# A change to a kernel

A Trainium2 kernel in raw Bass. Each change is traced through the code before it is run; then its result is given, and at the end why.

## The inputs

From the reference program:

~~~python
kernel_name = 'mk_adaln_attn_ffn_d2_seqx_r8_b4e510'
~~~

The reference program's inputs, by name, type and shape:

~~~text
x: float32 [4, 256, 256]
fside_BxSxS_0: float32 [4, 256, 256]
cond_512: float32 [4, 64]
L0_cond_w: float32 [256]
L0_cond_u: float32 [256]
L0_attn_Wq: float32 [256, 256]
L0_attn_bq: float32 [256]
L0_attn_Wk: float32 [256, 256]
L0_attn_bk: float32 [256]
L0_attn_Wv: float32 [256, 256]
L0_attn_bv: float32 [256]
L0_attn_Wo: float32 [256, 256]
L0_attn_bo: float32 [256]
L0_cond2_w: float32 [256]
L0_cond2_u: float32 [256]
L0_ffn_weight: bfloat16 [256, 256]
L1_cond_w: float32 [256]
L1_cond_u: float32 [256]
L1_attn_w_project: float32 [768, 256]
L1_attn_w_out: float32 [256, 256]
L1_cond2_w: float32 [256]
L1_cond2_u: float32 [256]
L1_ffn_wg_router: float32 [32, 256]
L1_ffn_w_gate: float32 [32, 256, 176]
L1_ffn_w_up: float32 [32, 256, 176]
L1_ffn_w_down: float32 [32, 176, 256]
L1_ffn_ws_gate: float32 [256, 352]
L1_ffn_ws_up: float32 [256, 352]
L1_ffn_ws_down: float32 [352, 256]
~~~

## The kernel

This version passes the check below. Parts that the changes do not touch are left out, as marked.

~~~python
from contextlib import ExitStack
import concourse.bass as bass
from concourse import mybir
P = 128
F32 = mybir.dt.float32
F32R = mybir.dt.float32r
BF16 = mybir.dt.bfloat16
I32 = mybir.dt.int32
U32 = mybir.dt.uint32
ACT = mybir.ActivationFunctionType
ALU = mybir.AluOpType
AX = mybir.AxisListType
B, T, C, TD = 4, 256, 256, 64
TOK = B * T
NC = C // P
NT = TOK // P
HEADS, HD = 16, 16
# ... lines 18 to 26 stand in the diff
E, TOPK, F, FS = 32, 6, 176, 352
CAP = 2 * (TOK * TOPK // E)
CT = CAP // P
GT = T // P
GROUPS = NT // GT
ROWS = E * CAP
GU = 3 * P
FR = F - P
FH = P // 2
FST = -(-FS // P)
RINGE = 4
LEFT = C
WEIGHTS = C + 1
RW = C + 1 + E
E4M3_MAX = 448.0
V_W, V_U = 0, CONDS * NC
V_BQ, V_BK = 2 * CONDS * NC, 2 * CONDS * NC + NC
V_BO, V_BV = V_BK + NC, V_BK + 2 * NC
V_MASK = V_BV + NC
V_N = V_MASK + 2
def build(nc, A, out):
    ctx = ExitStack()
    with ctx:
        def sb(name, shape, dt=F32):
            return ctx.enter_context(nc.sbuf_tensor(name, shape, dt))
# ... lines 52 to 54 left out
        def sem(name):
            if name not in sems:
                sems[name] = ctx.enter_context(nc.semaphore(name))
            return sems[name]
        x = sb("x", [P, NC, TOK])
        side = sb("side", [P, NC, TOK])
# ... lines 61 to 67 stand in the diff
        half_tf = sb("half_tf", [P, B])
        neg_out_tf = sb("neg_out_tf", [P, B])
# ... lines 70 to 72 left out
        decay_p = sb("decay_p", [P, CONDS * NC, B])
        decay_m = sb("decay_m", [P, CONDS * NC, B])
# ... lines 75 to 95 stand in the diff
        PJ = ps("PJ", [P, 512])
        OB = ps("OB", [P, 512])
# ... lines 98 to 130 left out
        y_token = sb("y_token", [P, RINGE, CT], U32)
        sg = sb("sg", [P, 2, 512])
# ... lines 133 to 139 stand in the diff
        nd = sb_early("nd", [P, 2, NC, T])
        rden = sb_early("rden", [P, 2, NC, T])
        wq = [sb_early(f"wq{l}", [P, NC, C]) for l in range(2)]
        wk = [sb_early(f"wk{l}", [P, NC, C]) for l in range(2)]
        wv = [sb_early(f"wv{l}", [P, NC, C]) for l in range(2)]
        wo = [sb_early(f"wo{l}", [P, NC, C]) for l in range(2)]
# ... lines 146 to 150 left out
        def over(t, lo, *shape):
            names = "abcd"[:len(t.shape) - 1]
            flat = t[tuple([slice(None)] * len(t.shape))].rearrange(f"p {' '.join(names)} -> p ({' '.join(names)})")
            n = 1
            for d in shape:
                n *= d
            names = "abcd"[:len(shape)]
            return flat[:, lo:lo + n].rearrange(f"p ({' '.join(names)}) -> p {' '.join(names)}",
                                                **dict(zip(names, shape)))
        w8f = over(c_all, 0, NC, C)
# ... lines 161 to 169 stand in the diff
        xe_rows = nc.dram_tensor("xe_rows", [ROWS, RW], F32).ap()
        odd_out = nc.dram_tensor("odd_out", [TOK, C], F32).ap()
# ... lines 172 to 185 stand in the diff
            eng.sem_inc(sem(f"settled_{who}"), 1)
        def fast(ap):
            return ap.bitcast(F32R)
        def tok(b):
# ... lines 190 to 195 stand in the diff
            return ek[:, kv, bass.ds(b, 1), :, :].rearrange("p b c t -> p (b c t)")
        @block.sync
        def _(eng):
            eng.dma_start(vec[:, :], A["vec"]).then_inc(sem("vec_in"), 16)
            eng.dma_start(cond[:, :, :], A["cond"].rearrange("(o b) t -> o b t", o=1).broadcast_to([P, B, TD])).then_inc(sem("cond_in"), 16)
# ... lines 201 to 204 left out
            eng.dma_start(ident[:, :], A["ident"]).then_inc(sem("const_in"), 16)
            eng.dma_start(ident_b[:, :], A["ident_b"]).then_inc(sem("const_in"), 16)
            eng.dma_start(causal_b[:, :], A["causal"]).then_inc(sem("const_in"), 16)
# ... lines 208 to 249 left out
            eng.wait_ge(sem("added_0"), 16 * CT * (E // 2))
# ... lines 251 to 257 stand in the diff
            eng.memset(decay_t[:, :, NC * T:NC * T + 1], 0.0).then_inc(sem("inner_made"), 1)
            def bonus(b, n, buf):
                eng.wait_ge(sem("bonus_exp"), n + 1)
# ... lines 261 to 263 left out
            def numerator(n, buf):
                eng.wait_ge(sem("bonus_made"), n + 1)
                if not (isinstance(n, int) and n == 0):
                    eng.wait_ge(sem("ratio_made"), n)
                eng.wait_ge(sem("backward"), 2 * n + 2)
# ... lines 269 to 282 stand in the diff
            eng.wait_ge(sem("amax_w"), 1)
# ... lines 284 to 303 stand in the diff
               .then_inc(sem("gmax_x"), 1)
            for b in range(B):
                eng.wait_ge(sem("y8_made"), b + 1)
                eng.tensor_tensor(x[:, :, tok(b)], x[:, :, tok(b)], y8[:, :, tok(b)], ALU.add).then_inc(sem("x_res_8"), 1)
# ... lines 308 to 317 left out
            def add(e, j, g):
# ... lines 319 to 338 left out
        def _(eng):
# ... lines 340 to 350 left out
            def spread_decay(i, b, n, buf):
                if not (isinstance(n, int) and n < 2):
                    eng.wait_ge(sem("backward"), 2 * (n - 1))
                for c in range(NC):
                    ins = eng.activation(decay_t[:, buf, c * T:(c + 1) * T], inner[:, :], ACT.Copy,
                                         scale=decay[:, i * NC + c, bass.ds(b, 1)])
                ins.then_inc(sem("decay_spread"), 1)
            def bonus_exp(i, b, n, buf):
                eng.wait_ge(sem("bonus_arg"), n + 1)
                for c in range(NC):
                    ins = eng.activation(eu[:, buf, 0, c, :], eu[:, buf, 1, c, :], ACT.Exp,
                                         bias=neg_ln_q[:, i * NC + c, bass.ds(b, 1)])
                ins.then_inc(sem("bonus_exp"), 1)
            def inverse(n):
                eng.wait_ge(sem("den_capped"), n + 1)
                eng.activation(rden[:, 1, :, :], rden[:, 0, :, :], ACT.Ln).then_inc(sem("den_ln"), 1)
                eng.wait_ge(sem("den_ln"), n + 1)
                eng.activation(rden[:, 1, :, :], rden[:, 1, :, :], ACT.Exp, scale=-1.0).then_inc(sem("den_inv"), 1)
# ... lines 369 to 372 left out
            eng.activation(neg_ln_q[:, :, :], decay_qg[:, :, :], ACT.Ln).then_inc(sem("ln_q"), 1)
            eng.wait_ge(sem("ln_q"), 1)
            eng.activation(den_cap[:, :, :], neg_ln_q[:, :, :], ACT.Exp, scale=-1.0).then_inc(sem("ln_q"), 1)
            eng.wait_ge(sem("ln_q_refined"), 4)
            bonus_exp(0, 0, 0, 0)
# ... lines 378 to 416 stand in the diff
            def sigmoid_x(L, b):
# ... lines 418 to 456 stand in the diff
            for b in range(B):
# ... lines 458 to 460 left out
            for b in range(B + 1):
                if b < B:
                    eng.wait_ge(sem("lin8_mm"), b + 1)
                    eng.activation(y8[:, :, tok(b)], S[:, b, :].rearrange("p (c t) -> p c t", c=NC), ACT.Copy,
                                   scale=scale_ab[:, 0:1]).then_inc(sem("y8_made"), 1)
                if b:
# ... lines 467 to 473 stand in the diff
                eng.activation(score[:, tiles, :], logit[:, tiles, :], ACT.Exp).then_inc(sem("score_exp"), 1)
                for t in range(q * GT, (q + 1) * GT):
                    eng.wait_ge(sem("x_tok_mm"), t + 1)
                    eng.activation(x_tok[:, t, 0:C], TB[:, t % 2, 0:C], ACT.Copy).then_inc(sem("x_tok_made"), 1)
            for n in range(TOK // 512 * FST):
                rows = slice(0, min(P, FS - n % FST * P))
# ... lines 480 to 518 left out
            group(E // RINGE - 1, False, True)
# ... lines 520 to 644 stand in the diff
                eng.wait_ge(sem("x8q_done"), b + 1)
# ... lines 646 to 773 left out
        def _(eng):
# ... lines 775 to 807 left out
                                       ALU.mult, ALU.add).then_inc(sem("forward"), 1)
                eng.wait_ge(sem("forward"), 2 * n + kv + 1)
# ... lines 810 to 817 left out
                                       ALU.mult, ALU.add).then_inc(sem("backward"), 1)
            def denominator(i, b, n, buf):
                eng.wait_ge(sem("backward"), 2 * n + 1)
                eng.wait_ge(sem("bonus_exp"), n + 1)
# ... lines 822 to 828 left out
            def refine(n):
                eng.wait_ge(sem("den_inv"), n + 1)
                eng.tensor_tensor(nd[:, 0, :, :], rden[:, 0, :, :], rden[:, 1, :, :], ALU.mult).then_inc(sem("newton"), 1)
                eng.wait_ge(sem("newton"), 2 * n + 1)
                eng.scalar_tensor_tensor(rden[:, 0, :, :], nd[:, 0, :, :], 2.0, rden[:, 1, :, :], ALU.subtract, ALU.mult)\
                   .then_inc(sem("newton"), 1)
# ... lines 835 to 841 stand in the diff
                eng.wait_ge(sem("newton"), 2 * n + 2)
                eng.scalar_tensor_tensor(rden[:, 1, :, :], sig[:, :, tok(b)], neg_out_tf[:, bass.ds(b, 1)],
                                         rden[:, 0, :, :], ALU.mult, ALU.mult).then_inc(sem("gated"), 1)
# ... lines 845 to 860 stand in the diff
            scan_forward(0, 0, 0, 0, 0)
            eng.wait_ge(sem("ln_q"), 2)
            eng.tensor_tensor(den_cap[:, :, :], den_cap[:, :, :], decay_qg[:, :, :], ALU.mult).then_inc(sem("ln_q_refined"), 1)
# ... lines 864 to 886 left out
            def condition(L, b):
                apply(c_all[:, :, tok(b)], 1 + 2 * L, b, ("c8_made", "c3_made")[L], f"sig_{L}", b + 1, 2 * B * (L + 1))
                if L == 0:
# ... lines 890 to 914 stand in the diff
                    bias = vec[:, V_BO + c:V_BO + c + 1] if L == 0 else 0.0
                    ins = eng.scalar_tensor_tensor(x[:, c, tok(b)], PJ[:, c * T:(c + 1) * T], bias,
                                                   x[:, c, tok(b)], ALU.add, ALU.add)
                ins.then_inc(sem(f"x_res_{L}"), 1)
# ... lines 919 to 927 left out
            def scale_of(j, gsem):
# ... lines 929 to 932 left out
                eng.reciprocal(inv8[:, j:j + 1], scale8[:, j:j + 1]).then_inc(sem("inv8"), 1)
                eng.wait_ge(sem("inv8"), 2 - j)
            def quantise_weight():
                scale_of(1, "gmax_w")
                eng.tensor_scalar(w8f[:, :, :], w8raw[:, :, :], inv8[:, 1:2], None, ALU.mult).then_inc(sem("w8q"), 1)
# ... lines 938 to 990 stand in the diff
            scale_of(0, "gmax_all")
            eng.tensor_tensor(scale_ab[:, :], scale8[:, 0:1], scale8[:, 1:2], ALU.mult).then_inc(sem("scale_ab"), 1)
            eng.wait_ge(sem("slots_zeroed"), 80)
            for b in range(B):
# ... lines 995 to 1001 stand in the diff
                return v.rearrange("p (t o) -> p t o", o=1).broadcast_to([P, GT, n])
# ... lines 1003 to 1137 left out
def layout(inputs):
# ... lines 1139 to 1145 left out
    vec = np.zeros((P, V_N), np.float32)
# ... lines 1147 to 1149 left out
    for at, n in ((V_BQ, "L0_attn_bq"), (V_BK, "L0_attn_bk"), (V_BO, "L0_attn_bo"), (V_BV, "L0_attn_bv")):
        vec[:, at:at + NC] = f32[n].reshape(NC, P).T
    for par in range(2):
        vec[(np.arange(P) // HD) % 2 == par, V_MASK + par] = HD ** -0.5
# ... lines 1154 to 1160 stand in the diff
        a[f"wq{l}"], a[f"wk{l}"], a[f"wv{l}"] = chunks(q.T), chunks(k.T), chunks(v.T)
        a[f"wo{l}"] = chunks(o.T)
# ... lines 1163 to 1168 left out
    wgu = np.zeros((E, C, GU), np.float32)
# ... lines 1170 to 1194 left out
~~~

## The check

Each version is built for the chip and then run in the instruction-level simulator with its race detector on. The run must end, and the outputs must be finite and agree with the reference within bounds. A version can fail by a data race, a semaphore race, a deadlock, NaN or inf, wrong values, a read of memory that it has not written, or a refusal by the build. The simulator fills memory that was never written with NaN and refuses most reads of bytes that still belong to an earlier tile.

## Change 1, to the kernel above

~~~diff
--- before.py
+++ after.py
@@ -18,9 +18,6 @@
 SLOT = 32
 HPT = P // SLOT
 QUADS = HEADS // HPT
-PAIRS = HEADS // 2
-RING = 4
-LAG = 3
 CONDS = 4
 HI, LO = 0, 1
 PRODUCTS = ((HI, HI), (HI, LO), (LO, HI))
@@ -61,7 +58,7 @@
         c_all = sb("c_all", [P, NC, TOK])
         sig = sb("sig", [P, NC, TOK])
         ek = sb("ek", [P, 2, B, NC, T])
-        ratio = sb("ratio", [P, CONDS, NC, TOK])
+        ratio = sb("ratio", [P, 2, NC, TOK])
         vec = sb("vec", [P, V_N])
         cond = sb("cond", [P, B, TD])
         tf = sb("tf", [P, B])
@@ -75,21 +72,25 @@
         decay_q = sb("decay_q", [P, CONDS * NC, B])
         ident = sb("ident", [P, P])
         ident_b = sb("ident_b", [P, P], BF16)
-        causal_b = sb("causal_b", [P, P], BF16)
+        causal_b = sb("causal_b", [P, 3 * P], BF16)
         decay_qg = sb("decay_qg", [P, CONDS * NC, B])
         inv_q = sb("inv_q", [P, CONDS * NC, B])
         neg_ln_q = sb("neg_ln_q", [P, CONDS * NC, B])
         den_cap = sb("den_cap", [P, CONDS * NC, B])
         inner = sb("inner", [P, T])
         decay_t = sb("decay_t", [P, 2, NC * T + 1])
-        cst = sb("cst", [P, NC, T])
-        q_sb = sb("q_sb", [P, QUADS, T])
-        k_sb = sb("k_sb", [P, NC, T])
-        v_sb = sb("v_sb", [P, T // P, HEADS, SLOT])
-        negmax = sb("negmax", [P, RING, 2, 2])
-        total = sb("total", [P, RING, 2, 2])
-        rtotal = sb("rtotal", [P, RING, 2, 2])
-        probT = sb("probT", [P, 2, 2, 3 * P])
+        cst = sb("cst", [P, 2, NC, T])
+        q_sb = sb("q_sb", [P, 2, QUADS, T])
+        k_sb = sb("k_sb", [P, 2, NC, T])
+        v_sb = sb("v_sb", [P, 2, T // P, HEADS, SLOT])
+        bq_masked = sb("bq_masked", [P, NC, 2])
+        negmax = sb("negmax", [P, 2, T // P, HPT, SLOT])
+        neg_rows = sb("neg_rows", [P, 2, T])
+        pick = sb("pick", [P, P])
+        ones_p = sb("ones_p", [P, 2, SLOT])
+        den_o = sb("den_o", [P, 2, T])
+        o_neg = sb("o_neg", [P, T])
+        hs = sb("hs", [P, FST, 512])
         o_sb = sb("o_sb", [P, NC, T])
         S = ps("S", [P, HPT, 512])
         TB = ps("TB", [P, 2, 512])
@@ -133,7 +134,7 @@
         early = ExitStack()
         def sb_early(name, shape, dt=F32):
             return early.enter_context(nc.sbuf_tensor(name, shape, dt))
-        prob = sb_early("prob", [P, RING, 2, 3 * P])
+        prob = sb_early("prob", [P, 2, HPT, 3 * P])
         eu = sb_early("eu", [P, 2, 2, NC, T])
         fwd = sb_early("fwd", [P, 2, NC, T])
         both = sb_early("both", [P, 2, NC, T])
@@ -161,9 +162,8 @@
         w8m = over(c_all, NC * C, NC, C)
         chosen = over(prob, 0, NT, TOPK, E)
         base = over(side, 0, NT, C)
-        hs = over(probT, 0, FST, 512)
         xg = over(ratio, 0, RINGE, CT, RW)
-        wgu = over(ratio, RINGE * CT * RW, RINGE, NC, GU)
+        wgu = over(ek, 0, RINGE, NC, GU)
         wd = over(x8m, 0, RINGE, 2, C)
         sil = over(ek, 3072, 2, CAP)
         ye_sb = over(sig, 0, 2, CT, C)
@@ -172,14 +172,13 @@
         block = ctx.enter_context(nc.Block())
         SPL = T // P
         HALVES = ((0, slice(0, P)), (1, slice(P, 3 * P)))
-        def ratios_of(L, b, last):
-            n = 1 + 2 * b + L * (2 * B)
-            if L == 0:
-                return ((1, b, n, 1), (2, 0, n + 1, 0)) if last else ((0, b + 1, n, 1), (1, b, n + 1, 0))
-            return ((3, b, n, 1),) if last else ((2, b + 1, n, 1), (3, b, n + 1, 0))
-        AT = (dict(spread=0, key=0, den=1, forward=2, backward=2, refine=3, done=3, bonus=1, num=2, inverse=2),
-              dict(spread=3, key=4, den=5, forward=6, backward=6, refine=7, done=7, bonus=5, num=6, inverse=6))
-        RESIDUAL_AT = 2
+        def ratio_of(L, b, u):
+            r = 2 * b + u // 2
+            if L and r == 2 * B - 1:
+                return None
+            i, bb = (0, r + 1) if r < B - 1 else (1, r - B + 1) if r < 2 * B - 1 else (2, 0)
+            n = 1 + r + 2 * B * L
+            return i + 2 * L, bb, n, n % 2
         Q_MIN, DEN_SCALE = 2.0 ** -33, 2.0 ** -24
         SCORING, PLACING = 13, 6
         def settle(eng, who):
@@ -190,6 +189,8 @@
             return bass.ds(b * T, T)
         def flat(ap):
             return ap.rearrange("p c t -> p (c t)")
+        def ratio_at(i, b):
+            return ratio[:, i // 2, :, tok(b)] if i % 2 else ratio[:, 1, :, tok(B - 1)]
         def by_batch(t):
             return t[:, :, T:].rearrange("p c (b t) -> p b c t", t=T)
         def ek_of(kv, b):
@@ -251,7 +252,17 @@
             eng.wait_ge(sem("merged"), 16)
         @block.gpsimd
         def _(eng):
-            eng.memset(v_sb[:, :, :, :], 0.0).then_inc(sem("v_zeroed"), 1)
+            eng.memset(v_sb[:, :, :, :, :], 0.0).then_inc(sem("v_zeroed"), 1)
+            eng.memset(negmax[:, :, :, :, :], 0.0).then_inc(sem("negmax_zeroed"), 1)
+            eng.memset(pick[:, :], 0.0).then_inc(sem("pick_made"), 1)
+            eng.memset(ones_p[:, :, :], 0.0).then_inc(sem("ones_p_made"), 1)
+            eng.wait_ge(sem("pick_made"), 1)
+            eng.wait_ge(sem("ones_p_made"), 1)
+            for i in range(HPT):
+                eng.memset(pick[i * SLOT:i * SLOT + 1, :], 1.0).then_inc(sem("pick_made"), 1)
+            eng.wait_ge(sem("pick_made"), 1 + HPT)
+            for par in range(2):
+                eng.memset(ones_p[:, par, par * HD:(par + 1) * HD], 1.0).then_inc(sem("ones_p_made"), 1)
             eng.memset(x8m[:, 0, :], 0.0).then_inc(sem("zeros_made"), 1)
             eng.memset(inner[:, 1:T], 1.0).then_inc(sem("inner_made"), 1)
             eng.memset(inner[:, 0:1], 0.0).then_inc(sem("inner_made"), 1)
@@ -269,14 +280,14 @@
                 settle(eng, "pool")
                 eng.tensor_tensor(nd[:, 1, :, :], both[:, 1, :, :], eu[:, buf, 1, :, :], ALU.add)\
                    .then_inc(sem("num_made"), 1)
-            def normalise(L, v, j):
-                eng.wait_ge(sem(f"rtotal_{L}"), v + 1)
+            def select(L, v):
+                eng.wait_ge(sem(f"exp_{L}"), v + 1)
                 settle(eng, "pool")
-                for h in range(2):
-                    for st, cols in HALVES:
-                        p = prob[:, j % RING, h, cols]
-                        ins = eng.tensor_scalar(p, p, rtotal[:, j % RING, st, h:h + 1], 1.0, ALU.mult, ALU.mult)
-                ins.then_inc(sem(f"normal_{L}"), 1)
+                for lo in (0, 2 * P):
+                    diag = prob[:, v % 2, :, lo:lo + P]
+                    ins = eng.affine_select(diag, diag, pattern=[[0, HPT], [1, P]], compare_op=ALU.is_ge, fill=0.0,
+                                            base=0, channel_multiplier=-1)
+                ins.then_inc(sem(f"select_{L}"), 1)
             eng.wait_ge(sem("side_in"), 16)
             bonus(0, 0, 0)
             numerator(0, 0)
@@ -284,20 +295,16 @@
             eng.partition_all_reduce(gmax[:, 1:2], amax_w[:, :], P, bass.bass_isa.ReduceOp.max)\
                .then_inc(sem("gmax_w"), 1)
             def attention(L):
-                for v in range(LAG - 1):
-                    normalise(L, v, v)
-                def batch(b, last):
-                    for j in range(PAIRS):
-                        if j < PAIRS - LAG + 1 or not last:
-                            normalise(L, b * PAIRS + j + LAG - 1, j + LAG - 1)
-                        for r, (i, bb, n, buf) in enumerate(ratios_of(L, b, last)):
-                            if j == AT[r]["bonus"]:
+                for b in range(B):
+                    for u in range(QUADS):
+                        ratio_now = ratio_of(L, b, u)
+                        if ratio_now:
+                            i, bb, n, buf = ratio_now
+                            if u % 2 == 0:
                                 bonus(bb, n, buf)
-                            if j == AT[r]["num"]:
+                            else:
                                 numerator(n, buf)
-                with eng.Fori(0, B - 1, 1) as b:
-                    batch(b, False)
-                batch(B - 1, True)
+                        select(L, b * QUADS + u)
             attention(0)
             eng.wait_ge(sem("amax_x"), B)
             eng.partition_all_reduce(amax_x[:, 1, :], amax_x[:, 0, :], P, bass.bass_isa.ReduceOp.max)\
@@ -378,39 +385,54 @@
             eng.wait_ge(sem("k_capped"), 2)
             eng.activation(ek[:, 0, 1:, :, :], ek[:, 1, 1:, :, :], ACT.Exp).then_inc(sem("k_exp"), 1)
             inverse(0)
-            def exps(L, v, j, first):
-                eng.wait_ge(sem(f"max_{L}"), v + 1)
-                if not (first and j < RING):
-                    eng.wait_ge(sem(f"turned_{L}"), v - RING + 1)
-                for h in range(2):
-                    for st, cols in HALVES:
-                        ins = eng.activation(prob[:, j % RING, h, cols], S[:, 2 * (j % 2) + h, cols], ACT.Exp,
-                                             bias=negmax[:, j % RING, st, h:h + 1],
-                                             accum_out=total[:, j % RING, st, h:h + 1])
-                ins.then_inc(sem(f"exp_{L}"), 1)
-            def turned_out(L, v, j):
-                eng.wait_ge(sem(f"turned_{L}"), v + 1)
-                eng.activation(probT[:, j % 2, :, :], TB[:, :, 0:3 * P], ACT.Copy).then_inc(sem(f"turned_out_{L}"), 1)
-            def o_out(L, b, c, first):
-                eng.wait_ge(sem(f"pv_{L}"), b * PAIRS + 4 * c + 4)
-                if c == 0 and not first:
+            def exps(L, v):
+                eng.wait_ge(sem(f"turned_score_{L}"), v + 1)
+                if v >= 2:
+                    eng.wait_ge(sem(f"pv_{L}"), v - 1)
+                eng.activation(prob[:, v % 2, :, :], S[:, :, 0:3 * P], ACT.Exp).then_inc(sem(f"exp_{L}"), 1)
+            def neg_out(L, v):
+                eng.wait_ge(sem(f"neg_mm_{L}"), v + 1)
+                if v >= 2:
+                    eng.wait_ge(sem(f"turned_score_{L}"), v - 1)
+                eng.activation(neg_rows[:, v % 2, :], TB[:, 0, 0:T], ACT.Copy).then_inc(sem(f"neg_out_{L}"), 1)
+            def totals_inverse(L, b, c):
+                eng.wait_ge(sem(f"pv_{L}"), b * QUADS + 2 * c + 2)
+                eng.activation(den_o[:, 0, :], TB[:, 1, 0:T], ACT.Ln).then_inc(sem("total_ln"), 1)
+                eng.wait_ge(sem("total_ln"), NC * (B * L + b) + c + 1)
+                eng.activation(den_o[:, 0, :], den_o[:, 0, :], ACT.Exp, scale=-1.0).then_inc(sem("total_inv"), 1)
+            def o_out(L, b, c):
+                eng.wait_ge(sem("o_scaled"), NC * (B * L + b) + c + 1)
+                if c == 0 and b:
                     eng.wait_ge(sem(f"y_mm_{L}"), b)
                 bias = vec[:, V_BV + c:V_BV + c + 1] if L == 0 else 0.0
-                eng.activation(o_sb[:, c, :], OB[:, 0:T], ACT.Identity, bias=bias)\
+                eng.activation(o_sb[:, c, :], o_neg[:, :], ACT.Identity, bias=bias, scale=-1.0)\
                    .then_inc(sem(f"o_out_{L}"), 1)
-            def k_out(L, b, first):
+            def q_out(L, b):
+                eng.wait_ge(sem(f"q_mm_{L}"), b + 1)
+                eng.wait_ge(sem("bq_masked"), 1)
+                if b >= 2:
+                    eng.wait_ge(sem(f"turned_score_{L}"), QUADS * (b - 1))
+                for c in range(NC):
+                    for par in range(2):
+                        bias = bq_masked[:, c, par:par + 1] if L == 0 else 0.0
+                        ins = eng.activation(q_sb[:, b % 2, 2 * c + par, :], PJ[:, c * T:(c + 1) * T], ACT.Identity,
+                                             bias=bias, scale=vec[:, V_MASK + par:V_MASK + par + 1])
+                ins.then_inc(sem(f"q_out_{L}"), 1)
+            def k_out(L, b):
                 eng.wait_ge(sem(f"k_mm_{L}"), b + 1)
-                if not first:
-                    eng.wait_ge(sem(f"score_{L}"), b * PAIRS)
+                if b >= 2:
+                    eng.wait_ge(sem(f"turned_score_{L}"), QUADS * (b - 1))
                 for c in range(NC):
                     bias = vec[:, V_BK + c:V_BK + c + 1] if L == 0 else 0.0
-                    ins = eng.activation(k_sb[:, c, :], PJ[:, c * T:(c + 1) * T], ACT.Identity, bias=bias)
+                    ins = eng.activation(k_sb[:, b % 2, c, :], PJ[:, c * T:(c + 1) * T], ACT.Identity, bias=bias)
                 ins.then_inc(sem(f"k_out_{L}"), 1)
             def v_out(L, b):
                 eng.wait_ge(sem(f"v_mm_{L}"), b + 1)
                 eng.wait_ge(sem("v_zeroed"), 1)
+                if b >= 2:
+                    eng.wait_ge(sem(f"pv_{L}"), QUADS * (b - 1))
                 for par in range(2):
-                    ins = eng.activation(v_sb[:, :, par::2, par * HD:(par + 1) * HD],
+                    ins = eng.activation(v_sb[:, b % 2, :, par::2, par * HD:(par + 1) * HD],
                                          PJ[:, :].rearrange("p (t h d) -> p t h d", t=SPL, h=HEADS)[:, :, par::2, :],
                                          ACT.Copy)
                 ins.then_inc(sem(f"v_out_{L}"), 1)
@@ -418,39 +440,46 @@
                 eng.wait_ge(sem(f"x_res_{L}"), b + 1)
                 eng.activation(sig[:, :, tok(b)], x[:, :, tok(b)], ACT.Sigmoid).then_inc(sem(f"sig_{L}"), 1)
             def attention(L):
-                k_out(L, 0, True)
-                exps(L, 0, 0, True)
+                q_out(L, 0)
+                k_out(L, 0)
                 v_out(L, 0)
-                for v in range(1, LAG):
-                    exps(L, v, v, True)
-                def batch(b, first, last):
-                    for j in range(PAIRS):
-                        for r, (i, bb, n, buf) in enumerate(ratios_of(L, b, last)):
-                            if j == AT[r]["spread"]:
-                                spread_decay(i, bb, n, buf)
-                        if j == PAIRS // NC:
-                            o_out(L, b, 0, first)
-                        turned_out(L, b * PAIRS + j, j)
-                        if j == PAIRS - LAG and not last:
-                            k_out(L, b + 1, False)
-                        for r, (i, bb, n, buf) in enumerate(ratios_of(L, b, last)):
-                            if j == AT[r]["inverse"]:
-                                inverse(n)
-                        if j < PAIRS - LAG or not last:
-                            exps(L, b * PAIRS + j + LAG, j + LAG, first)
-                        for r, (i, bb, n, buf) in enumerate(ratios_of(L, b, last)):
-                            if j == AT[r]["key"]:
-                                bonus_exp(i, bb, n, buf)
-                        if last and j == PAIRS - 2:
-                            for done in range(B - 1):
-                                sigmoid_x(L, done)
-                    o_out(L, b, 1, first)
-                    if not last:
-                        v_out(L, b + 1)
-                batch(0, True, False)
-                with eng.Fori(1, B - 1, 1) as b:
-                    batch(b, False, False)
-                batch(B - 1, False, True)
+                neg_out(L, 0)
+                for b in range(B):
+                    for u in range(QUADS):
+                        v = b * QUADS + u
+                        ratio_now = ratio_of(L, b, u)
+                        if ratio_now and u % 2 == 0:
+                            i, bb, n, buf = ratio_now
+                            spread_decay(i, bb, n, buf)
+                            bonus_exp(i, bb, n, buf)
+                        if b == 0 and u == 2:
+                            q_out(L, 1)
+                        exps(L, v)
+                        if v + 1 < B * QUADS:
+                            neg_out(L, v + 1)
+                        if u == 0 and b:
+                            totals_inverse(L, b - 1, 1)
+                        if u == 2:
+                            totals_inverse(L, b, 0)
+                        if ratio_now and u % 2 == 0:
+                            inverse(n)
+                        if u == 0 and b:
+                            o_out(L, b - 1, 1)
+                        if u == 2:
+                            o_out(L, b, 0)
+                        if b == 0 and u == 2:
+                            k_out(L, 1)
+                        if 0 < b < B - 1 and u == 0:
+                            q_out(L, b + 1)
+                        if 0 < b < B - 1 and u == 1:
+                            k_out(L, b + 1)
+                        if b < B - 1 and u == 3:
+                            v_out(L, b + 1)
+                totals_inverse(L, B - 1, 1)
+                o_out(L, B - 1, 1)
+                if L == 0:
+                    for done in range(B - 1):
+                        sigmoid_x(L, done)
             attention(0)
             sigmoid_x(0, B - 1)
             eng.wait_ge(sem("inv8"), 2)
@@ -467,7 +496,8 @@
                     sigmoid_x(8, b - 1)
             eng.preload_act_table_set("natural_log_exp_and_others")
             attention(1)
-            sigmoid_x(1, B - 1)
+            for b in range(B):
+                sigmoid_x(1, b)
             for q in range(GROUPS):
                 tiles = slice(q * GT, (q + 1) * GT)
                 eng.wait_ge(sem("logit_made"), q + 1)
@@ -520,125 +550,131 @@
             y_out(E - 1, RINGE - 1, E // RINGE - 1)
         @block.tensor
         def _(eng):
-            def project(dst, w, n_out):
+            def project(b, w, n_out):
                 for c in range(NC):
                     for k in range(NC):
-                        ins = eng.matmul(dst[:, c * T:(c + 1) * T], w[:, k, c * P:(c + 1) * P], cst[:, k, :],
+                        ins = eng.matmul(PJ[:, c * T:(c + 1) * T], w[:, k, c * P:(c + 1) * P], cst[:, b % 2, k, :],
                                          start=k == 0, stop=k == NC - 1)
                 ins.then_inc(sem(n_out), 1)
-            def q_mm(L, b, first):
-                if first:
+            def q_mm(L, b):
+                if b == 0:
                     eng.wait_ge(sem(f"w{L}_in"), 64)
-                if not first:
-                    eng.wait_ge(sem("ratio_made"), 2 * b + 2 * B * L)
-                elif L:
-                    eng.wait_ge(sem("c_ready_1"), 1)
+                    if L:
+                        eng.wait_ge(sem("c_ready_1"), 1)
+                    else:
+                        eng.wait_ge(sem("ratio_made"), 1)
                 else:
-                    eng.wait_ge(sem("ratio_made"), 1)
-                if not first:
+                    eng.wait_ge(sem("ratio_made"), b + 1 + 2 * B * L)
                     eng.wait_ge(sem(f"v_out_{L}"), b)
-                    if not (isinstance(b, int) and b == 1):
-                        eng.wait_ge(sem(f"x_res_{L}"), b - 1)
-                project(PJ, wq[L], f"q_mm_{L}")
+                project(b, wq[L], f"q_mm_{L}")
             def k_mm(L, b):
                 eng.wait_ge(sem(f"q_out_{L}"), b + 1)
-                project(PJ, wk[L], f"k_mm_{L}")
-            def v_mm(L, b, t):
-                if t == 0:
+                project(b, wk[L], f"k_mm_{L}")
+            def v_mm(L, b):
+                eng.wait_ge(sem(f"k_out_{L}"), b + 1)
+                if b >= 2:
+                    eng.wait_ge(sem(f"x_res_{L}"), b - 1)
+                for t in range(SPL):
+                    for k in range(NC):
+                        ins = eng.matmul(PJ[:, t * C:(t + 1) * C], cst[:, b % 2, k, t * P:(t + 1) * P], wv[L][:, k, :],
+                                         start=k == 0, stop=k == NC - 1)
+                ins.then_inc(sem(f"v_mm_{L}"), 1)
+            def y_mm(L, b):
+                eng.wait_ge(sem(f"o_out_{L}"), NC * (b + 1))
+                if b == B - 1:
+                    eng.wait_ge(sem(f"x_res_{L}"), b)
+                else:
+                    eng.wait_ge(sem(f"k_out_{L}" if b < B - 2 else f"v_out_{L}"), min(b + 3, B))
+                for c in range(NC):
+                    for k in range(NC):
+                        ins = eng.matmul(PJ[:, c * T:(c + 1) * T], wo[L][:, k, c * P:(c + 1) * P], o_sb[:, k, :],
+                                         start=k == 0, stop=k == NC - 1)
+                ins.then_inc(sem(f"y_mm_{L}"), 1)
+            def scores(L, v):
+                b, u = v // QUADS, v % QUADS
+                if u == 0:
                     eng.wait_ge(sem(f"k_out_{L}"), b + 1)
-                for k in range(NC):
-                    ins = eng.matmul(PJ[:, t * C:(t + 1) * C], cst[:, k, t * P:(t + 1) * P], wv[L][:, k, :],
-                                     start=k == 0, stop=k == NC - 1)
-                if t == SPL - 1:
-                    ins.then_inc(sem(f"v_mm_{L}"), 1)
-            def y_mm(L, b, c, last):
-                if c == 0:
-                    eng.wait_ge(sem(f"o_out_{L}"), NC * (b + 1))
-                    if last:
-                        eng.wait_ge(sem(f"x_res_{L}"), b)
-                    else:
-                        eng.wait_ge(sem(f"v_out_{L}"), b + 2)
-                for k in range(NC):
-                    ins = eng.matmul(PJ[:, c * T:(c + 1) * T], wo[L][:, k, c * P:(c + 1) * P], o_sb[:, k, :],
-                                     start=k == 0, stop=k == NC - 1)
-                if c == NC - 1:
-                    ins.then_inc(sem(f"y_mm_{L}"), 1)
-            def scores(L, v, j, first):
-                q, c = j // 2, j // 4
-                if not first:
+                if v >= 2:
                     eng.wait_ge(sem(f"exp_{L}"), v - 1)
+                for i in range(HPT):
+                    eng.matmul(S[:, i, 0:3 * P], ident_b[:, :], causal_b[:, :], start=True, stop=False)
                 for st, cols in HALVES:
-                    for h in range(2):
-                        i = 2 * (j % 2) + h
+                    for i in range(HPT):
                         rows = slice(i * SLOT, (i + 1) * SLOT)
-                        eng.matmul(S[:, i, cols], q_sb[rows, q, st * P:(st + 1) * P], k_sb[rows, c, 0:P * (st + 1)],
-                                   start=True, stop=False)
-                    for h in range(2):
-                        ins = eng.matmul(S[:, 2 * (j % 2) + h, cols.stop - P:cols.stop], ident_b[:, :],
-                                         causal_b[:, :], start=False, stop=True)
+                        ins = eng.matmul(S[:, i, cols], q_sb[rows, b % 2, u, st * P:(st + 1) * P],
+                                         k_sb[rows, b % 2, u // 2, 0:P * (st + 1)], start=False, stop=st == 1)
                 ins.then_inc(sem(f"score_{L}"), 1)
-            def turn(L, v, j, first):
-                eng.wait_ge(sem(f"normal_{L}"), v + 1)
-                if not first:
-                    eng.wait_ge(sem(f"turned_out_{L}"), v)
-                for h in range(2):
-                    for f in range(3):
-                        ins = eng.transpose(TB[:, h, f * P:(f + 1) * P], prob[:, j % RING, h, f * P:(f + 1) * P],
-                                            ident[:, :])
-                ins.then_inc(sem(f"turned_{L}"), 1)
-            def pv(L, b, v, j, first):
-                if j == 0:
+            def turned_scores(L, v):
+                b, u = v // QUADS, v % QUADS
+                eng.wait_ge(sem(f"max_{L}"), min(v + 2, B * QUADS))
+                eng.wait_ge(sem(f"neg_out_{L}"), v + 1)
+                for kt, (q_cols, cols) in enumerate(((slice(0, T), slice(0, T)), (slice(P, T), slice(T, 3 * P)))):
+                    for i in range(HPT):
+                        rows = slice(i * SLOT, (i + 1) * SLOT)
+                        eng.matmul(S[:, i, cols], k_sb[rows, b % 2, u // 2, kt * P:(kt + 1) * P],
+                                   q_sb[rows, b % 2, u, q_cols], start=True, stop=False)
+                    for i in range(HPT):
+                        rows = slice(i * SLOT, (i + 1) * SLOT)
+                        ins = eng.matmul(S[:, i, cols], pick[rows, :], neg_rows[rows, v % 2, q_cols], start=False, stop=True)
+                ins.then_inc(sem(f"turned_score_{L}"), 1)
+            def neg_mm(L, v):
+                eng.wait_ge(sem(f"max_{L}"), v + 1)
+                if v:
+                    eng.wait_ge(sem(f"neg_out_{L}"), v)
+                for st in range(T // P):
+                    ins = eng.matmul(TB[:, 0, st * P:(st + 1) * P], negmax[:, v % 2, st, :, :].rearrange("p i s -> p (i s)"),
+                                     ident[:, :], start=True, stop=True)
+                ins.then_inc(sem(f"neg_mm_{L}"), 1)
+            def pv(L, v):
+                b, u = v // QUADS, v % QUADS
+                c, par = u // 2, u % 2
+                chunk = NC * (B * L + b) + c
+                if u == 0:
                     eng.wait_ge(sem(f"v_out_{L}"), b + 1)
-                if j % 4 == 0 and not (first and j == 0):
-                    eng.wait_ge(sem(f"o_out_{L}"), b * NC + j // 4)
-                eng.wait_ge(sem(f"turned_out_{L}"), v + 1)
-                c, par = j // 4, j // 2 % 2
-                for half in range(2):
-                    for h in range(2):
-                        i = 2 * (j % 2) + h
-                        head = HEADS // NC * c + 2 * i + par
-                        q_cols, p_cols = (slice(0, T), slice(0, T)) if half == 0 else (slice(P, T), slice(T, 3 * P))
-                        ins = eng.matmul(OB[i * SLOT:(i + 1) * SLOT, q_cols], v_sb[:, half, head, :],
-                                         probT[:, j % 2, h, p_cols], start=half == 0 and par == 0,
-                                         stop=half == 1 and par == 1)
+                if par == 0 and chunk:
+                    eng.wait_ge(sem("o_scaled"), chunk)
+                eng.wait_ge(sem(f"select_{L}"), v + 1)
+                for dst, w in ((OB, None), (TB[:, 1, :], ones_p)):
+                    for half, q_cols, p_cols in ((0, slice(0, T), slice(0, T)), (1, slice(P, T), slice(T, 3 * P))):
+                        for i in range(HPT):
+                            head = HEADS // NC * c + 2 * i + par
+                            lhs = ones_p[:, par, :] if w is not None else v_sb[:, b % 2, half, head, :]
+                            ins = eng.matmul(dst[i * SLOT:(i + 1) * SLOT, q_cols], lhs, prob[:, v % 2, i, p_cols],
+                                             start=half == 0 and par == 0, stop=half == 1 and par == 1)
                 ins.then_inc(sem(f"pv_{L}"), 1)
             def attention(L):
-                q_mm(L, 0, True)
+                q_mm(L, 0)
                 k_mm(L, 0)
                 eng.wait_ge(sem("const_in"), 48)
+                eng.wait_ge(sem("pick_made"), 1 + HPT)
+                eng.wait_ge(sem("ones_p_made"), 3)
                 if L:
                     eng.wait_ge(sem("y8_made"), B)
-                eng.wait_ge(sem(f"k_out_{L}"), 1)
-                scores(L, 0, 0, True)
-                for t in range(SPL):
-                    v_mm(L, 0, t)
-                for v in range(1, LAG):
-                    scores(L, v, v, v == 1)
-                def batch(b, first, last):
-                    for j in range(PAIRS):
-                        v = b * PAIRS + j
-                        turn(L, v, j, first and j == 0)
-                        if j == PAIRS - LAG and not last:
-                            pv(L, b, v, j, first)
-                            k_mm(L, b + 1)
-                            eng.wait_ge(sem(f"k_out_{L}"), b + 2)
-                        if j < PAIRS - LAG or not last:
-                            scores(L, v + LAG, (j + LAG) % PAIRS, False)
-                        if j < NC and not first:
-                            y_mm(L, b - 1, j, False)
-                        if j != PAIRS - LAG or last:
-                            pv(L, b, v, j, first)
-                        if j == PAIRS - LAG - 1 and not last:
-                            q_mm(L, b + 1, False)
-                        if j >= PAIRS - SPL and not last:
-                            v_mm(L, b + 1, j - PAIRS + SPL)
-                    if last:
-                        for c in range(NC):
-                            y_mm(L, b, c, True)
-                batch(0, True, False)
-                with eng.Fori(1, B - 1, 1) as b:
-                    batch(b, False, False)
-                batch(B - 1, False, True)
+                scores(L, 0)
+                v_mm(L, 0)
+                neg_mm(L, 0)
+                for b in range(B):
+                    for u in range(QUADS):
+                        v = b * QUADS + u
+                        if v + 1 < B * QUADS:
+                            scores(L, v + 1)
+                        if v:
+                            pv(L, v - 1)
+                        if b == 0 and u == 2:
+                            q_mm(L, 1)
+                        if b == 0 and u == 3:
+                            v_mm(L, 1)
+                        if 0 < b < B - 1:
+                            (q_mm, k_mm, None, v_mm)[u] and (q_mm, k_mm, None, v_mm)[u](L, b + 1)
+                        if b and u == 2:
+                            y_mm(L, b - 1)
+                        turned_scores(L, v)
+                        if v + 1 < B * QUADS:
+                            neg_mm(L, v + 1)
+                        if b == 0 and u == 2:
+                            k_mm(L, 1)
+                pv(L, B * QUADS - 1)
+                y_mm(L, B - 1)
             attention(0)
             eng.wait_ge(sem("w8q_done"), 1)
             for b in range(B):
@@ -835,7 +871,7 @@
             def make_ratio(i, b, n):
                 eng.wait_ge(sem("newton"), 2 * n + 2)
                 eng.wait_ge(sem("num_made"), n + 1)
-                eng.tensor_tensor(ratio[:, i, :, tok(b)], rden[:, 0, :, :], nd[:, 1, :, :], ALU.mult)\
+                eng.tensor_tensor(ratio_at(i, b), rden[:, 0, :, :], nd[:, 1, :, :], ALU.mult)\
                    .then_inc(sem("ratio_made"), 1)
             def gate(b, n, sigmoid, nsig):
                 eng.wait_ge(sem(sigmoid), nsig)
@@ -845,16 +881,20 @@
             def next_input(L, b, n, ngate):
                 eng.wait_ge(sem("gated"), ngate)
                 eng.wait_ge(sem("num_made"), n + 1)
-                if not (isinstance(b, int) and b == 0):
-                    eng.wait_ge(sem(f"v_mm_{L}"), b)
-                eng.tensor_tensor(cst[:, :, :], rden[:, 1, :, :], nd[:, 1, :, :], ALU.mult)\
+                if b >= 2:
+                    eng.wait_ge(sem(f"v_mm_{L}"), b - 1)
+                eng.tensor_tensor(cst[:, b % 2, :, :], rden[:, 1, :, :], nd[:, 1, :, :], ALU.mult)\
                    .then_inc(sem("ratio_made"), 1)
             def apply(dst, i, b, done, sigmoid, nsig, nratio):
                 eng.wait_ge(sem(sigmoid), nsig)
                 eng.wait_ge(sem("ratio_made"), nratio)
                 eng.scalar_tensor_tensor(dst, sig[:, :, tok(b)], neg_out_tf[:, bass.ds(b, 1)],
-                                         ratio[:, i, :, tok(b)], ALU.mult, ALU.mult).then_inc(sem(done), 1)
+                                         ratio_at(i, b), ALU.mult, ALU.mult).then_inc(sem(done), 1)
             bonus_arg(0, 0, 0, 0)
+            eng.tensor_tensor(bq_masked[:, :, :],
+                              vec[:, V_BQ:V_BQ + NC].rearrange("p (c o) -> p c o", o=1).broadcast_to([P, NC, 2]),
+                              vec[:, V_MASK:V_MASK + 2].rearrange("p (o m) -> p o m", o=1).broadcast_to([P, NC, 2]),
+                              ALU.mult).then_inc(sem("bq_masked"), 1)
             eng.wait_ge(sem("side_rest_in"), 16)
             eng.tensor_scalar(ek[:, 1, 1:, :, :], by_batch(side), 30.0, None, ALU.min).then_inc(sem("k_capped"), 1)
             eng.wait_ge(sem("k_exp"), 1)
@@ -890,25 +930,25 @@
                     eng.wait_ge(sem("c8_made"), b + 1)
                     eng.tensor_reduce(amax_x[:, 0, b:b + 1], c_all[:, :, tok(b)], AX.XY, ALU.max,
                                       apply_absolute_value=True).then_inc(sem("amax_x"), 1)
-            def q_out(L, b, first):
-                eng.wait_ge(sem(f"q_mm_{L}"), b + 1)
-                if not first:
-                    eng.wait_ge(sem(f"score_{L}"), b * PAIRS)
-                for c in range(NC):
-                    for par in range(2):
-                        bias = vec[:, V_BQ + c:V_BQ + c + 1] if L == 0 else 0.0
-                        ins = eng.tensor_scalar(q_sb[:, 2 * c + par, :], PJ[:, c * T:(c + 1) * T], bias,
-                                                vec[:, V_MASK + par:V_MASK + par + 1], ALU.add, ALU.mult)
-                ins.then_inc(sem(f"q_out_{L}"), 1)
-            def maxima(L, v, j):
+            def maxima(L, v):
                 eng.wait_ge(sem(f"score_{L}"), v + 1)
+                eng.wait_ge(sem("negmax_zeroed"), 1)
+                if v >= 2:
+                    eng.wait_ge(sem(f"neg_mm_{L}"), v - 1)
                 for st, cols in HALVES:
-                    ins = eng.tensor_reduce(negmax[:, j % RING, st, :], S[:, 2 * (j % 2):2 * (j % 2) + 2, cols],
-                                            AX.X, ALU.max, negate=True)
+                    ins = eng.tensor_reduce(negmax[:, v % 2, st, :, 0], S[:, :, cols], AX.X, ALU.max, negate=True)
                 ins.then_inc(sem(f"max_{L}"), 1)
-            def totals(L, v, j):
-                eng.wait_ge(sem(f"exp_{L}"), v + 1)
-                eng.reciprocal(rtotal[:, j % RING, :, :], total[:, j % RING, :, :]).then_inc(sem(f"rtotal_{L}"), 1)
+            def scale_o(L, b, c):
+                chunk = NC * (B * L + b) + c
+                eng.wait_ge(sem("total_inv"), chunk + 1)
+                eng.tensor_tensor(den_o[:, 1, :], TB[:, 1, 0:T], den_o[:, 0, :], ALU.mult).then_inc(sem("total_refined"), 1)
+                eng.wait_ge(sem("total_refined"), 2 * chunk + 1)
+                eng.scalar_tensor_tensor(den_o[:, 1, :], den_o[:, 1, :], 2.0, den_o[:, 0, :], ALU.subtract, ALU.mult)\
+                   .then_inc(sem("total_refined"), 1)
+                eng.wait_ge(sem("total_refined"), 2 * chunk + 2)
+                if chunk:
+                    eng.wait_ge(sem(f"o_out_{L}"), NC * b + c) if NC * b + c else eng.wait_ge(sem("o_out_0"), NC * B)
+                eng.tensor_tensor(o_neg[:, :], OB[:, 0:T], den_o[:, 1, :], ALU.mult).then_inc(sem("o_scaled"), 1)
             def residual(L, b):
                 eng.wait_ge(sem(f"y_mm_{L}"), b + 1)
                 for c in range(NC):
@@ -938,53 +978,40 @@
                 eng.wait_ge(sem("w8q"), 1)
                 quantise(w8[:, :, :], w8f[:, :, :], w8m[:, :, :], "w8q", 1)
             def attention(L):
-                q_out(L, 0, True)
-                for v in range(LAG):
-                    maxima(L, v, v)
-                    if v:
-                        totals(L, v - 1, v - 1)
+                maxima(L, 0)
                 if L == 0:
                     quantise_weight()
-                def batch(b, first, last):
-                    for j in range(PAIRS):
-                        v = b * PAIRS + j
-                        if j < PAIRS - LAG or not last:
-                            maxima(L, v + LAG, j + LAG)
-                        if j < PAIRS - LAG + 1 or not last:
-                            totals(L, v + LAG - 1, j + LAG - 1)
-                        if j == RESIDUAL_AT and not first:
-                            residual(L, b - 1)
-                        for r, (i, bb, n, buf) in enumerate(ratios_of(L, b, last)):
-                            if j == AT[r]["key"]:
+                for b in range(B):
+                    for u in range(QUADS):
+                        if b * QUADS + u + 1 < B * QUADS:
+                            maxima(L, b * QUADS + u + 1)
+                        ratio_now = ratio_of(L, b, u)
+                        if ratio_now:
+                            i, bb, n, buf = ratio_now
+                            if u % 2 == 0:
                                 bonus_arg(i, bb, n, buf)
                                 scan_forward(i, bb, n, buf, 0)
-                            if j == AT[r]["den"]:
                                 scan_backward(n, buf, 0)
                                 denominator(i, bb, n, buf)
-                            if j == AT[r]["forward"]:
+                            else:
                                 scan_forward(i, bb, n, buf, 1)
-                            if j == AT[r]["backward"]:
                                 scan_backward(n, buf, 1)
-                            if j == AT[r]["refine"]:
                                 refine(n)
-                                if i == 2 * L and not last:
+                                if i == 2 * L and bb:
                                     gate(bb, n, *(("sig_made", 1), ("sig_8", bb + 1))[L])
-                            if j == AT[r]["done"]:
-                                if i == 2 * L and not last:
                                     next_input(L, bb, n, bb + 1 if L == 0 else B + bb)
                                 else:
                                     make_ratio(i, bb, n)
-                        if j == PAIRS - LAG - 1 and not last:
-                            q_out(L, b + 1, False)
-                    if last:
-                        for done in range(B - 1):
-                            condition(L, done)
-                        residual(L, b)
-                        condition(L, b)
-                batch(0, True, False)
-                with eng.Fori(1, B - 1, 1) as b:
-                    batch(b, False, False)
-                batch(B - 1, False, True)
+                        if u == 0 and b:
+                            scale_o(L, b - 1, 1)
+                        if u == 2:
+                            scale_o(L, b, 0)
+                        if u == 3 and b:
+                            residual(L, b - 1)
+                scale_o(L, B - 1, 1)
+                residual(L, B - 1)
+                for b in range(B):
+                    condition(L, b)
             attention(0)
             eng.wait_ge(sem("gmax_x"), 1)
             eng.tensor_reduce(gmax[:, 0:1], amax_x[:, 1, :], AX.X, ALU.max).then_inc(sem("gmax_all"), 1)
@@ -995,7 +1022,7 @@
                 eng.wait_ge(sem("x8_scaled"), b + 1)
                 quantise(x8[:, :, tok(b)], c_all[:, :, tok(b)], x8m[:, :, tok(b)], "x8q", 3 * b)
             eng.wait_ge(sem("v_mm_0"), B)
-            apply(cst[:, :, :], 2, 0, "c_ready_1", "sig_8", 1, 2 * B + 1)
+            apply(cst[:, 0, :, :], 2, 0, "c_ready_1", "sig_8", 1, 2 * B + 1)
             attention(1)
             lg = PJ[:, 0:NT * E].rearrange("p (t e) -> p t e", t=NT)
             def along(v, n):
@@ -1154,7 +1181,8 @@
     a["vec"] = vec
     a["ident"] = np.eye(P, dtype=np.float32)
     a["ident_b"] = np.eye(P).astype(bf16)
-    a["causal"] = np.where(np.arange(P)[None, :] > np.arange(P)[:, None], -1e30, 0.0).astype(bf16)
+    causal = np.where(np.arange(P)[None, :] > np.arange(P)[:, None], -1e30, 0.0)
+    a["causal"] = np.concatenate([causal, np.zeros((P, P)), causal], 1).astype(bf16)
     proj = f32["L1_attn_w_project"]
     for l, (q, k, v, o) in enumerate(((f32["L0_attn_Wq"], f32["L0_attn_Wk"], f32["L0_attn_Wv"], f32["L0_attn_Wo"]),
                                       (proj[:C], proj[C:2 * C], proj[2 * C:], f32["L1_attn_w_out"]))):
~~~

### Trace

1. Hunks in order.
- Constants: PAIRS, RING and LAG go.
- Tensors: `ratio` shrinks to 2 slots. `cst`, `q_sb`, `k_sb`, `v_sb` get a ring of two. `bq_masked`, `negmax`, `neg_rows`, `pick`, `ones_p`, `den_o`, `o_neg`, `hs` are new or reshaped. `probT`, `total`, `rtotal` go and `prob` is reshaped.
- Views: `wgu` moves to `ek`.
- Schedule: `ratio_of` replaces `ratios_of`/`AT`; `ratio_at` is new.
- Pool: memsets, `select`. ACT: `exps`, `neg_out`, `totals_inverse`, `o_out`, `q_out`. PE: `scores`, `turned_scores`, `neg_mm`, `pv`, `y_mm`. DVE: `maxima`, `scale_o`, `next_input`.
- Layout: `causal` becomes [P, 3P].

2. Views. `wgu` takes 4*2*384 = 3072 elements of `ek` (4096); `sil` starts at 3072 and takes 768, ending at 3840. `xg` takes 4*3*289 = 3468 of `ratio`'s 4096. `chosen` needs 1536 of `prob`'s 3072. All fit. The wait before the `wgu` load is left out. Its old place reached `ratio` element 6539, inside slot 3, whose readers come after `ratio_made` 16; by then the last use of `ek` in n=15 is over. The SBUF change is about +26 KiB of additions against 16 KiB of `ratio` and 6 KiB of `probT`, near +4 KiB; the total cannot be formed.

3. Ratio numbering. For L=0, r=0..2 gives (0, 1..3), r=3..6 gives (1, 0..3), r=7 gives (2, 0), with n=1..8. For L=1, r=0..6 gives n=9..15 and r=7 gives None. One `ratio_made` per n, so input b of layer 0 is at count b+1 and of layer 1 at b+9; `q_mm` waits `b + 1 + 2 * B * L`, which matches. `condition` waits 8 and 16; `c_ready_1` waits 9. `ratio_at(2, 0)` is slot 1, tok(3). Does `make_ratio(3, 3)` at n=15 overwrite it early? Its reader, `apply(cst[:, 0, ...], 2, 0, ...)`, precedes attention(1) on the same queue, and layer 1's `q_mm` waits `c_ready_1`. It survives until read.

4. Scores. Bank i receives `causal_b` over 384 columns with start=True, then row tile i adds columns 0:128 and 128:384 with start=False. The mask layout is causal, zero, causal, matching `HALVES`. Could different row tiles meet in one bank? Row tile i writes only bank i. The Trainium skill's PSUM page says a start clears the bits of the whole bank on the quadrants the matmul writes, so the second start in `turned_scores` (kt=1, columns 256:384) matters: the kt=0 columns are already finished by their `pick` matmul and are not added to again.

5. Ownership of S. Order on PE: scores(0), neg_mm(0) waiting max 1, scores(1), turned(0) waiting max 2, then scores(2) waiting exp 1. In general scores(v+1) waits exp >= v, so exps(v-1), the reader of turned(v-1), is done. turned(v) waits max v+2, so maxima(v+1) has read its scores; for v=15 the `min` gives 16. No two engines hold S together.

6. Mathematics of the shift. `neg_mm` transposes `negmax` to rows (i s); only s=0 carries a value, the rest are the Pool zeros that `maxima` awaits with `negmax_zeroed`. `pick` has row 32i all ones, so each key row gets -max of its query. `select` keeps q - p >= 0 in columns 0:128 and 256:384; the middle block is wholly allowed. Unmasked exponentials in the upper triangle are replaced, not multiplied, by 0.

7. `pv`. Half 0 covers queries 0:256, half 1 covers 128:256; start only at half 0, par 0, per quadrant i. `ones_p` puts totals in 16 rows per parity, in TB bank 1, while `neg_mm` uses TB bank 0. Bank 1 then goes to ACT (Ln after pv 2c+2), to DVE after `total_inv`, and back to PE through `o_scaled` >= chunk. This also protects `den_o` and OB. The result (x-2)*inv is negated, and `o_out` uses scale=-1.0. `o_neg` is guarded by `o_out` >= NC*b+c; layer 1's first chunk waits `o_out_0` 8. Signs and banks agree.

8. Rings. `q_out` and `k_out` wait turned_score 4(b-1), `v_out` pv 4(b-1), and `next_input` v_mm b-1: each is the completion of batch b-2. `prob` waits pv v-1 and `neg_rows` turned v-1. `negmax` waits neg_mm v-1. Every count frees the right slot. At the layer boundary, `v_mm_0` >= B and `c_ready_1` cover `cst` slot 0, and slot 1 follows.

9. PJ. PE order: q0 k0 v0, q1 k1 v1, then in b=1: q2, k2, y0, v2. y_mm(0) waits k_out 3; v_mm(2) waits x_res 1; q_mm(3) waits v_out 3; y_mm(1) waits k_out 4; v_mm(3) waits x_res 2; y_mm(2) waits v_out 4; y_mm(3) waits x_res 3. Every evacuation is awaited.

10. Can the interleaving hang? b=0, u=0: ACT's `bonus_exp(1)` needs `bonus_arg`, behind maxima(1); scores(1) needs only max 1. exps(0) follows turned(0). u=1: numerator(1) needs backward 4, given by DVE in the same trip; select(1) follows and pv(1) awaits it only in u=2. u=2: q_mm(1) needs ratio_made 2 from u=1; q_out(1) precedes exps(2) on ACT and q_mm(1) precedes turned(2) on PE. k_mm(1) comes after neg_mm(3); k_out(1) comes after o_out(0,0), whose scale_o follows denominator(2). Then scores(4) finds k_out 2.

11. Middle trip, b=1, u=3: v_mm(2) stands before turned(7) and needs residual(0) on DVE. DVE there runs maxima(8), needing scores(8), already issued earlier in that trip with k_out 3, then next_input(3) needing v_mm 2, then residual(0) needing y_mm 1 from u=2. No cycle. Last trip: pv(15), totals, scale_o, o_out, y_mm(3), residual(3) follow in a line.

12. New operands. Pool memsets start at partitions 0, 32, 64, 96; `pick_made` reaches 5 and `ones_p_made` 3, as PE waits. ACT reads PSUM and takes [P,1] scale and bias; `bq_masked` is the masked bias. `affine_select` works on SBUF, so GpSimd touches no PSUM. Semaphores `total_ln` and `total_refined` are awaited at exact running counts.

13. Forecast: no hazard survived the traced places. The riskiest access is `turned_scores` overwriting S under `maxima`, closed by the wait for max `min(v + 2, B * QUADS)`. Residual risk lies in the SBUF total and the left-out waits of the `wgu` load. A pass is expected.

Verdict before the run: it passes the check (chance of passing: 82 in 100).

### Result

The version passed the check. It also gave the right result on a Trainium2 chip.

## Why change 1 passed

A near version failed with a data race:

~~~text
RaceCondition: Serialization hazard (Pool instruction with Q7 core 2 writing SBUF partitions 32-47 then Pool instruction with Q7 core 0 writing SBUF partitions 32-47): the earlier instruction is Pool instruction #8 and engine Pool is only synchronized with Pool instructions through #7 when the current instruction issues; two Q7 cores both reading, or both writing, the same 16 SBUF partitions at the same time can corrupt data and hang the Pool engine (seen on trn2 hardware). Make the Pool engine wait for the earlier instruction's completion before it issues the current one.
Earlier instruction:
[cut]
~~~

From that version to this one (the hunks that bear on the fault; 3 others are left out):

~~~diff
--- before.py
+++ after.py
@@ -258,7 +258,8 @@
             eng.memset(ones_p[:, :, :], 0.0).then_inc(sem("ones_p_made"), 1)
             eng.wait_ge(sem("pick_made"), 1)
+            eng.wait_ge(sem("ones_p_made"), 1)
             for i in range(HPT):
                 eng.memset(pick[i * SLOT:i * SLOT + 1, :], 1.0).then_inc(sem("pick_made"), 1)
-            eng.wait_ge(sem("ones_p_made"), 1)
+            eng.wait_ge(sem("pick_made"), 1 + HPT)
             for par in range(2):
                 eng.memset(ones_p[:, par, par * HD:(par + 1) * HD], 1.0).then_inc(sem("ones_p_made"), 1)
~~~

The place most easily broken is the new run of Pool memsets. A memset that starts at partition 0 over all partitions gives 32-47 to Q7 core 2. `eng.memset(pick[i * SLOT:i * SLOT + 1, :], 1.0)` with i=1 starts at partition 32, so core 0 takes those partitions. The message supplies the rule: the Pool engine must wait for the earlier instruction before such a re-mapped one.

In the near version the loop followed only `eng.wait_ge(sem("pick_made"), 1)`. Likely #7 is `memset(pick[:, :], 0.0)`, #8 is `memset(ones_p[:, :, :], 0.0)`, and the later write is the i=1 pick row. That fits "only synchronized ... through #7". The different tensors do not help: the hazard is on the partitions.

Here `eng.wait_ge(sem("ones_p_made"), 1)` stands before the loop. The opposite pair, pick rows and then the partition-0 `ones_p[:, par, ...]` memsets, is kept apart by `eng.wait_ge(sem("pick_made"), 1 + HPT)`, that is 5. The four pick rows start at 0, 32, 64 and 96, in disjoint groups of 16, so they need no wait among themselves. The GPSIMD page of the Trainium skill agrees that consecutive Pool instructions are no barrier between cores.

The trace in hindsight. The hand-off counts of steps 5, 7, 8 and 9 recount correctly and carry the verdict. The real Pool risk was not closed: step 12 lists starts "0, 32, 64, 96" and the final counts 5 and 3 that PE awaits, but never asks which Q7 core writes which partitions, nor uses the two waits around the pick loop.

Step 11 is false: "then next_input(3) needing v_mm 2". At b=1, u=3, r is 3, so `ratio_of` gives (1, 0) with n=4 and DVE runs `make_ratio(1, 0, 4)`; that next input came at u=1. The conclusion of no cycle stands.

Step 2 leaves the SBUF total and the `wgu` load's wait on left-out lines; the pass settles that the build fits and that this run raised no race there.

To carry over. When a change adds Pool memsets with different start partitions, map each to its Q7 cores and check that a wait separates any two in which different cores touch the same 16 partitions, even for different tensors.
